# A change to a kernel

A Trainium2 kernel in raw Bass. Each change is traced through the code before it is run; then its result is given, and at the end why.

## The inputs

From the reference program:

~~~python
kernel_name = 'mk_decoder_postln_d1_seqx_r8_835e7f'
~~~

The reference program's inputs, by name, type and shape:

~~~text
x: float32 [8, 256, 128]
ctx_1024: float32 [8, 256, 128]
mask_BxS2_bf1: bool [8, 256]
L0_attn_w_in: float32 [384, 128]
L0_attn_w_out: float32 [128, 128]
L0_attn_beta: float32 [16, 11]
L0_xattn_Wq: float32 [128, 128]
L0_xattn_bq: float32 [128]
L0_xattn_Wk: float32 [128, 128]
L0_xattn_bk: float32 [128]
L0_xattn_Wv: float32 [128, 128]
L0_xattn_bv: float32 [128]
L0_xattn_Wp: float32 [128, 128]
L0_xattn_bp: float32 [128]
L0_ffn_Wr: float32 [128, 8]
L0_ffn_W1: float32 [8, 128, 512]
L0_ffn_W3: float32 [8, 128, 512]
L0_ffn_W2: float32 [8, 512, 128]
~~~

## The kernel

This version passes the check below. Parts that the changes do not touch are left out, as marked.

~~~python
from contextlib import ExitStack
import numpy as np
import concourse.bass as bass
from concourse import mybir
ALU = mybir.AluOpType
ACT = mybir.ActivationFunctionType
AX = mybir.AxisListType
F32 = mybir.dt.float32
BF16 = mybir.dt.bfloat16
U32 = mybir.dt.uint32
U8 = mybir.dt.uint8
P = 128
NB, S, D = 8, 256, 128
T = NB * S
NT = S // P
H, DH = 16, 8
M = 11
SC = float(np.float32(DH ** -0.5))
E, K, F = 8, 2, 512
CAP = 640
CT = CAP // P
FT = F // P
HALF = CAP // 2
ROW = D + 2
NROWS = E * CAP
EPS = 1e-5
CLAMP = 10000.0
FAR = 1.0e6
NOWHERE = 1 << 20
MASKED = 1.0e30
NSLOT = 8
QK_BUFS = 3
X_BUFS = 4
R2 = float(np.sqrt(2.0))
Q_PART = (0, 0, 0, 1, 1, 2)
K_PART = (0, 1, 2, 0, 1, 0)
MASK_ROW = 6 * DH
MAX_ROW = MASK_ROW + 1
C_ID, C_COS, C_SIN, C_TRI, C_BLK, C_SGN, C_IOTA, C_SGNC = 0, 128, 384, 640, 768, 800, 928, 960
NCONST = 961
W_Q, W_KV, W_O, W_XQ, W_XQR, W_XK, W_XKR, W_XV, W_XP = (128 * i for i in (0, 1, 3, 4, 5, 6, 7, 8, 9))
NWA = 128 * 11
# ... lines 43 to 59 left out
def build(nc, x_d, ctx_d, mrow_d, mcol_d, beta_d, wa_d, bias_d, brow_d, wr_d, w1_d, w3_d, w2_d, const_d, dest_d,
          rows_d, out_d):
    ctx = ExitStack()
    with ctx:
        def sb(name, shape, dt=F32):
            return ctx.enter_context(nc.sbuf_tensor(name, shape, dt))
        def sem(name):
            return ctx.enter_context(nc.semaphore(name))
        def dram(name, shape, dt=F32):
            return nc.dram_tensor(name, shape, dt, kind="Internal").ap()
# ... lines 70 to 72 left out
        banks = [ctx.enter_context(nc.psum_tensor(f"bank{i}", [P, 512], F32)) for i in range(2)]
        pairs = [ctx.enter_context(nc.psum_tensor(f"pair{i}", [P, 1024], F32)) for i in range(3)]
        BK = [banks[0][:, :], banks[1][:, :]] + [pairs[i // 2][:, 512 * (i % 2):512 * (i % 2) + 512] for i in range(6)]
        cn = sb("cn", [P, NCONST])
        wa = sb("wa", [P, NWA])
        wr = sb("wr", [P, E])
        bias = sb("bias", [P, 4])
        brow = sb("brow", [P, 2 * D])
        betas = sb("betas", [P, M])
        bm = sb("bm", [P, M, 32])
        mrow8 = sb("mrow8", [NB, S], U8)
        maskb = sb("maskb", [NB, S], BF16)
        mcol8 = sb("mcol8", [P, NB * NT], U8)
        tmask = sb("tmask", [P, NB * NT])
        dest = sb("dest", [P, NB, NT, K], U32)
        idb = sb("idb", [P, P], BF16)
        trib = sb("trib", [P, P], BF16)
        onesb = sb("onesb", [P, P], BF16)
        halfs = sb("halfs", [P, 16])
        zrow = sb("zrow", [P, 4 * ROW])
        ident = cn[:, C_ID:C_ID + P]
        xin = [sb(f"xin{i}", [P, NT, D]) for i in range(X_BUFS)]
        xres = sb("xres", [P, NB, NT, D])
        cin = [sb(f"cin{i}", [P, NT, D]) for i in range(2)]
        xT = sb("xT", [P, S])
        cT = sb("cT", [P, S])
        x1T = sb("x1T", [P, S])
        feat = [sb(f"feat{i}", [P, M, 2, S]) for i in range(2)]
        sq = sb("sq", [P, 2, 2 * S])
        val = [sb(f"val{i}", [P, NT, D]) for i in range(2)]
        kvt = sb("kvt", [P, M, 32])
        wq_ = sb("wcomb", [P, M, 32])
        tmp32 = sb("tmp32", [P, 3, 32])
        wbd = [sb(f"wbd{i}", [P, M, P]) for i in range(2)]
        oT = sb("oT", [P, S])
        ypre = sb("ypre", [P, NT, D])
# ... lines 109 to 113 left out
        rc = sb("rc", [P, 2, S])
        rs = sb("rs", [P, 2, S])
        rsum = sb("rsum", [P, 2, S])
        rr = sb("rr", [P, 2, S])
        parts = [sb(f"parts{i}", [P, 3, 2, S], BF16) for i in range(2)]
# ... lines 119 to 155 left out
        def carve(tile, at, n):
            return tile[:, :, :, :].rearrange("p a b c -> p (a b c)")[:, at:at + n]
# ... lines 158 to 165 left out
        def spare(tile, at):
            f32 = tile[:, :, :].rearrange("p h s -> p (h s)").bitcast(F32)
            return f32[:, at * 4 * D:(at + 1) * 4 * D].rearrange("p (t d) -> p t d", d=D)
        yl = [[spare(qb[0], 2 * i + k) for k in range(K)] for i in range(2)]
        fin = [spare(qb[1], i) for i in range(2)]
        st6d = sb("st6d", [P, 16, 6])
        mvd = sb("mvd", [P, 16, 2])
        ved = sb("ved", [P, 16])
        rstdd = sb("rstdd", [P, 16])
        names = {}
        def s_(name):
            if name not in names:
                names[name] = sem(name)
            return names[name]
        par = lambda b: b % 2
        LAG = 2
        A_STEPS = range(-2, NB + LAG)
        block = ctx.enter_context(nc.Block())
        @block.sync
        def _(sp):
            def load_x(b):
                if b >= X_BUFS:
                    sp.wait_ge(s_("x1_sum"), b - X_BUFS + 1)
                sp.dma_start(xin[b % X_BUFS][:, :, :], x_d[b * S:(b + 1) * S, :].rearrange("(t p) d -> p t d", p=P)) \
                    .then_inc(s_(f"x_in{b % X_BUFS}"), 16)
            def load_c(b):
                if b >= 2:
                    sp.wait_ge(s_("cT_mm"), b - 1)
                sp.dma_start(cin[par(b)][:, :, :], ctx_d[b * S:(b + 1) * S, :].rearrange("(t p) d -> p t d", p=P)) \
                    .then_inc(s_(f"c_in{par(b)}"), 16)
            def store_parts(b):
                sp.wait_ge(s_("rope_hi"), b + 1)
                sp.wait_ge(s_("rope_mid"), b + 1)
                sp.wait_ge(s_("rope_lo"), b + 1)
                sp.dma_start(parts_d[:, b], parts[par(b)][:, :, :, :]).then_inc(s_(f"parts_out{par(b)}"), 16)
            load_x(0)
            sp.dma_start(cn[:, :], const_d).then_inc(s_("const_in"), 16)
# ... lines 203 to 248 left out
            def put_max(b):
                sp.wait_ge(s_("mT_ev"), b + 1)
                sp.wait_ge(s_("m_mm"), NSLOT * (b + 1))
                for r in range(3):
                    sp.dma_start(qb[b % QK_BUFS][MAX_ROW + r:MAX_ROW + r + 1, :, :], mT[par(b)][H * r:H * r + H, :]) \
                        .then_inc(s_(f"max_put{b % QK_BUFS}"), 16)
# ... lines 255 to 260 left out
            def load_w(e):
                if e >= 2:
                    sp.wait_ge(s_("ye_mm"), CT * (e - 1))
                sm = s_(f"w_in{par(e)}")
                sp.dma_start(w1[par(e)], w1_d[e]).then_inc(sm, 16)
                sp.dma_start(w3[par(e)], w3_d[e]).then_inc(sm, 16)
                sp.dma_start(w2[par(e)][:, :, :], w2_d[e].rearrange("(f p) d -> p f d", p=P)).then_inc(sm, 16)
            def load_xe(e):
                if e >= 2:
                    sp.wait_ge(s_(f"ye_out{par(e)}"), 16 * CT * (e // 2))
                sp.dma_start(xe[par(e)], xe_d[e * CAP:(e + 1) * CAP, :].rearrange("(c p) r -> p c r", p=P)) \
                    .then_inc(s_(f"xe_in{par(e)}"), 16)
# ... lines 273 to 283 left out
            def load_y(c):
                for k in range(K):
                    r = k * T + c * 4 * P
                    sp.dma_start(yl[par(c)][k][:, :, :], yb_d[r:r + 4 * P, :].rearrange("(t p) d -> p t d", p=P)) \
                        .then_inc(s_(f"y_in{par(c)}"), 16)
# ... lines 289 to 299 left out
            sp.wait_ge(s_("out_done1"), 32)
            sp.wait_ge(s_("xe_cleared"), 16 * (NROWS // (4 * P)))
            sp.wait_ge(s_("y_cleared"), 16 * (K * T // (4 * P)))
        @block.tensor
        def _(pe):
            b_T, b_Q, b_KV, b_V2, b_ST, b_O, b_R1, b_R2 = BK
            def mm(out, lhsT, rhs, start=True, stop=True):
                return pe.matmul(out, lhsT, rhs, start=start, stop=stop)
            def transposes(i):
                if 0 <= i + 2 < NB:
                    b = i + 2
                    pe.wait_ge(s_(f"x_in{b % X_BUFS}"), 16 * (b // X_BUFS + 1))
                    if b == 0:
                        pe.wait_ge(s_("const_in"), 16)
                    else:
                        pe.wait_ge(s_("xT_ev"), b)
                    if b >= 3 + LAG:
                        pe.wait_ge(s_("cT_ev"), b - 2 - LAG)
                    for t in range(NT):
                        ins = pe.transpose(b_T[:, t * P:(t + 1) * P], xin[b % X_BUFS][:, t, :], ident)
                    ins.then_inc(s_("xT_mm"), 1)
                if 0 <= i - LAG < NB:
                    b = i - LAG
                    pe.wait_ge(s_(f"c_in{par(b)}"), 16 * (b // 2 + 1))
                    pe.wait_ge(s_("xT_ev"), min(NB, b + LAG + 3))
                    if b >= 1:
                        pe.wait_ge(s_("cT_ev"), b)
                    for t in range(NT):
                        ins = pe.transpose(b_T[:, 256 + t * P:256 + (t + 1) * P], cin[par(b)][:, t, :], ident)
                    ins.then_inc(s_("cT_mm"), 1)
                    pe.wait_ge(s_("x1_done"), NT * (b + 1))
                    pe.wait_ge(s_("y_clip"), 2 * min(NB, b + LAG + 2))
                    for t in range(NT):
                        ins = pe.transpose(b_Q[:, t * P:(t + 1) * P], xres[:, b, t, :], ident)
                    ins.then_inc(s_("x1T_mm"), 1)
            def out_features(b, ms):
                if ms[0] == 0:
                    pe.wait_ge(s_("wbd_set"), 4 * (b + 1))
                    pe.wait_ge(s_("f_dve"), 4 * (b + 1))
                    pe.wait_ge(s_("f_pool"), 2 * (b + 1))
                    pe.wait_ge(s_("f8"), b + 1)
                    if b >= 1:
                        pe.wait_ge(s_("oT_ev"), b)
                for m in ms:
                    ins = mm(b_O[:, 0:S], wbd[par(b)][:, m, :], feat[par(b)][:, m, 0, :], m == 0, m == M - 1)
                if ms[-1] == M - 1:
                    ins.then_inc(s_("out_mm"), 1)
            def key_value(b):
                pe.wait_ge(s_("f_dve"), 4 * (b + 1))
                pe.wait_ge(s_("f_pool"), 2 * (b + 1))
                pe.wait_ge(s_("f8"), b + 1)
                pe.wait_ge(s_("val_ev"), b + 1)
                if b >= 1:
# ... lines 353 to 359 left out
            def project(b):
                pe.wait_ge(s_("xT_ev"), b + 1)
                if b == 0:
                    pe.wait_ge(s_("wa_in"), 16)
                if b >= 2 + LAG:
                    pe.wait_ge(s_("x1T_ev"), b - 1 - LAG)
                if b >= 1:
                    pe.wait_ge(s_("y_clip"), 2 * b)
                    pe.wait_ge(s_("val_ev"), b)
                mm(b_Q[:, 0:S], wa[:, W_Q:W_Q + D], xT[:, :])
                for t in range(NT):
                    ins = mm(b_KV[:, t * 256:(t + 1) * 256], xT[:, t * P:(t + 1) * P], wa[:, W_KV:W_KV + 2 * D])
                ins.then_inc(s_("qkv_mm"), 1)
            def rope_project(b):
                pe.wait_ge(s_("cT_ev"), b + 1)
                pe.wait_ge(s_("x1_sum"), min(NB, b + LAG))
                if b == 0:
                    pe.wait_ge(s_("rot_signs"), 2)
                for t in range(NT):
                    ins = mm(b_V2[:, t * P:(t + 1) * P], cT[:, t * P:(t + 1) * P], wa[:, W_XV:W_XV + D])
                ins.then_inc(s_("v2_mm"), 1)
                if b >= 1:
                    pe.wait_ge(s_("rope_mul"), 4 * b)
                mm(b_R1[:, S:2 * S], wa[:, W_XK:W_XK + D], cT[:, :])
                mm(b_R2[:, S:2 * S], wa[:, W_XKR:W_XKR + D], cT[:, :])
                pe.wait_ge(s_("x1T_ev"), b + 1)
                mm(b_R1[:, 0:S], wa[:, W_XQ:W_XQ + D], x1T[:, :])
                mm(b_R2[:, 0:S], wa[:, W_XQR:W_XQR + D], x1T[:, :]).then_inc(s_("rope_mm"), 1)
            def out_project(b):
                pe.wait_ge(s_("oT_ev"), b + 1)
                if b >= 1:
                    pe.wait_ge(s_("x1_sum"), b)
                if b >= LAG:
                    pe.wait_ge(s_("v2_ev"), b - LAG + 1)
                for t in range(NT):
                    ins = mm(b_V2[:, t * P:(t + 1) * P], oT[:, t * P:(t + 1) * P], wa[:, W_O:W_O + D])
                ins.then_inc(s_("y_mm"), 1)
            for i in A_STEPS:
                transposes(i)
                if 0 <= i < NB:
                    out_features(i, list(range(0, 5)))
                if 0 <= i + 1 < NB:
                    key_value(i + 1)
                if 0 <= i < NB:
                    out_features(i, list(range(5, M)))
                if 0 <= i + 2 < NB:
                    project(i + 2)
                if 0 <= i - LAG < NB:
                    rope_project(i - LAG)
                if 0 <= i < NB:
                    out_project(i)
            od, gb = BK[0], BK[1]
            m_pair, e_pair = pairs[0:2], pairs[2]
            def m_slot(n):
                b, k = divmod(n, NSLOT)
                c, hq = divmod(k, 4)
                if n == 0:
                    pe.wait_ge(s_("rope_mul"), 4 * NB)
                    pe.wait_ge(s_("v2_ev"), NB)
                    pe.wait_ge(s_("x1_sum"), NB)
# ... lines 420 to 428 left out
            def max_transpose(b):
                pe.wait_ge(s_("nm_done"), b + 1)
                g_free(("mt", b))
                for c in range(NT):
                    ins = pe.transpose(gb[0:3 * H, :].bitcast(BF16)[:, c * P:(c + 1) * P],
                                       nm[:, c, :, :].rearrange("p r h -> p (r h)"), idb[:, :])
                ins.then_inc(s_("mT_mm"), 1)
            def e_slot(n):
                b, k = divmod(n, NSLOT)
                hq, kc = divmod(k, 2)
                if k == 0:
                    pe.wait_ge(s_(f"max_put{b % QK_BUFS}"), 48 * (b // QK_BUFS + 1))
                if n >= 1:
                    pe.wait_ge(s_("exp_done"), n)
                for g in range(4):
                    h = 4 * hq + g
                    ins = mm(e_pair[:, g * S:(g + 1) * S], kb[b % QK_BUFS][:, h, kc * P:(kc + 1) * P],
                             qb[b % QK_BUFS][:, h, :])
                ins.then_inc(s_("e_mm"), 1)
# ... lines 448 to 463 left out
            def g_free(use):
                if last[0] is not None:
                    name, c = last[0]
                    pe.wait_ge(s_(readers[name][0]), readers[name][1] * (c + 1))
                last[0] = use
            def wp(b):
                pe.wait_ge(s_("odn_done"), b + 1)
                g_free(("wp", b))
                for t in range(NT):
                    for tt in range(2):
                        ins = mm(gb[:, t * P:(t + 1) * P], odn[:, tt * S + t * P:tt * S + (t + 1) * P],
                                 wa[:, W_XP + tt * D:W_XP + (tt + 1) * D], tt == 0, tt == 1)
                ins.then_inc(s_("wp_mm"), 1)
            def x2_transpose(b):
                pe.wait_ge(s_("x2_done"), NT * (b + 1))
                g_free(("x2t", b))
                for t in range(NT):
                    ins = pe.transpose(gb[:, t * P:(t + 1) * P], x2[:, b, t, :], ident)
                ins.then_inc(s_("x2T_mm"), 1)
            def logits(b):
                pe.wait_ge(s_("x2T_ev"), b + 1)
                g_free(("log", b))
                for t in range(NT):
                    ins = mm(gb[:, t * E:(t + 1) * E], x2T[:, t * P:(t + 1) * P], wr[:, :])
                ins.then_inc(s_("lg_mm"), 1)
# ... lines 489 to 519 left out
            def xe_transpose(e):
                pe.wait_ge(s_(f"xe_in{par(e)}"), 16 * (e // 2 + 1))
                if e == 0:
                    pe.wait_ge(s_("pm_done"), NB)
                else:
                    pe.wait_ge(s_("xeT_ev"), 2 * e)
                for c in range(CT):
                    ins = pe.transpose(BK[c // 4][:, (c % 4) * P:(c % 4 + 1) * P], xe[par(e)][:, c, 0:D], ident)
                    if c >= 3:
                        ins.then_inc(s_("xeT_mm"), 1)
# ... lines 530 to 542 left out
            def down(e):
                pe.wait_ge(s_("hid_done"), 2 * FT * (e + 1))
                for c in range(CT):
                    if c % 4 == 0 and e >= 1:
                        pe.wait_ge(s_("ye_ev"), CT * e - (1 if c == 0 else 0))
                    o = pairs[2][:, c * P:(c + 1) * P]
                    for f in range(FT):
                        ins = mm(o, hid[par(e)][:, f, c * P:(c + 1) * P], w2[par(e)][:, f, :], f == 0, f == FT - 1)
                    ins.then_inc(s_("ye_mm"), 1)
            xe_transpose(0)
            for e in range(E):
                hidden(e)
                if e + 1 < E:
                    xe_transpose(e + 1)
                down(e)
        @block.scalar
        def _(act):
            b_T, b_Q, b_KV, b_V2, b_ST, b_O, b_R1, b_R2 = BK
            for i in A_STEPS:
                if 0 <= i + 2 < NB:
                    b = i + 2
                    act.wait_ge(s_("xT_mm"), b + 1)
                    if b >= 1:
                        act.wait_ge(s_("qkv_mm"), b)
                    act.copy(xT[:, :], b_T[:, 0:S]).then_inc(s_("xT_ev"), 1)
                if 0 <= i - LAG < NB:
                    b = i - LAG
                    act.wait_ge(s_("cT_mm"), b + 1)
                    if b >= 1:
                        act.wait_ge(s_("rope_mm"), b)
                    act.copy(cT[:, :], b_T[:, S:2 * S]).then_inc(s_("cT_ev"), 1)
                    act.wait_ge(s_("x1T_mm"), b + 1)
                    act.copy(x1T[:, :], b_Q[:, 0:S]).then_inc(s_("x1T_ev"), 1)
                if 0 <= i < NB:
                    act.wait_ge(s_("out_mm"), i + 1)
                    if i >= 1:
                        act.wait_ge(s_("y_mm"), i)
                    act.copy(oT[:, :], b_O[:, 0:S]).then_inc(s_("oT_ev"), 1)
                if 0 <= i + 2 < NB:
                    b = i + 2
                    act.wait_ge(s_("qkv_mm"), b + 1)
                    act.wait_ge(s_("y_clip"), 2 * (b + 1))
                    act.copy(val[par(b)][:, :, :],
                             b_KV.rearrange("p (t k n) -> p t k n", t=NT, k=2)[:, :, 1, :]).then_inc(s_("val_ev"), 1)
                    fq = feat[par(b)]
                    act.activation(sq[:, 0, :], fq[:, 1].rearrange("p a s -> p (a s)"), ACT.Square, scale=0.5) \
                        .then_inc(s_("sq2"), 1)
                if 0 <= i - LAG < NB:
                    b = i - LAG
                    act.wait_ge(s_("rope_sum"), b + 1)
                    if b >= 2:
                        act.wait_ge(s_(f"parts_out{par(b)}"), 16 * (b // 2))
                    act.copy(parts[par(b)][:, 0], rsum[:, :, :]).then_inc(s_("rope_hi"), 1)
                if 0 <= i + 2 < NB:
                    b = i + 2
                    fq = feat[par(b)]
                    act.wait_ge(s_("t2"), b + 1)
                    act.activation(sq[:, 1, :], fq[:, 2].rearrange("p a s -> p (a s)"), ACT.Square, scale=R2) \
                        .then_inc(s_("sq4"), 1)
                    act.wait_ge(s_("t4"), b + 1)
                    act.activation(fq[:, 8].rearrange("p a s -> p (a s)"), fq[:, 4].rearrange("p a s -> p (a s)"),
                                   ACT.Square, scale=R2).then_inc(s_("f8"), 1)
                if 0 <= i - LAG < NB:
                    b = i - LAG
                    act.wait_ge(s_("rope_r"), b + 1)
                    act.copy(parts[par(b)][:, 1], rr[:, :, :]).then_inc(s_("rope_mid"), 1)
                if 0 <= i + 1 < NB:
                    b = i + 1
                    act.wait_ge(s_("w_done"), b + 1)
                    for g in range(4):
                        act.copy(wbd[par(b)][32 * g:32 * g + 32, :, 32 * g:32 * g + 32], wq_[32 * g:32 * g + 32, :, :]) \
                            .then_inc(s_("wbd_set"), 1)
            gb = BK[1]
            for n in range(NSLOT * (NB + 3)):
                b, k = divmod(n, NSLOT)
                if k == 1 and 0 <= b - 1 < NB:
                    c = b - 1
                    act.wait_ge(s_("mT_mm"), c + 1)
                    if c >= QK_BUFS:
                        act.wait_ge(s_(f"max_put{c % QK_BUFS}"), 48 * (c // QK_BUFS))
                    if c >= 2:
                        act.wait_ge(s_(f"max_put{(c - 2) % QK_BUFS}"), 48 * ((c - 2) // QK_BUFS + 1))
                    act.copy(mT[par(c)][:, :], gb[0:3 * H, :].bitcast(BF16)[:, 0:S]).then_inc(s_("mT_ev"), 1)
                m = n - 12
                if 0 <= m < NSLOT * NB:
# ... lines 628 to 632 left out
                if k == 2 and 0 <= b - 3 < NB:
                    c = b - 3
                    act.wait_ge(s_("x2T_mm"), c + 1)
                    act.copy(x2T[:, :], gb[:, 0:S]).then_inc(s_("x2T_ev"), 1)
                if k == 5 and 0 <= b - 3 < NB:
                    c = b - 3
                    act.wait_ge(s_("dv_done"), c + 1)
                    act.activation(ev[:, :], dv[:, :], ACT.Exp).then_inc(s_("ev_done"), 1)
            for e in range(E):
                def take_xeT(e):
                    act.wait_ge(s_("xeT_mm"), 2 * e + 1)
                    act.copy(xeT[par(e)][:, 0:4 * P], BK[0][:, :]).then_inc(s_("xeT_ev"), 1)
                    act.wait_ge(s_("xeT_mm"), 2 * e + 2)
                    act.copy(xeT[par(e)][:, 4 * P:CAP], BK[1][:, 0:P]).then_inc(s_("xeT_ev"), 1)
                if e == 0:
                    take_xeT(0)
# ... lines 649 to 658 left out
        def _(dve):
# ... lines 660 to 662 left out
            def link(ins):
                chain[0] += 1
                ins.then_inc(s_("dve_chain"), 1)
                dve.wait_ge(s_("dve_chain"), chain[0])
            def keep(ins):
                chain[0] += 1
                ins.then_inc(s_("dve_chain"), 1)
                return chain[0]
            def need(at):
                dve.wait_ge(s_("dve_chain"), at)
# ... lines 673 to 688 left out
            link(ts(bias[:, 2:4], bias[:, 2:4], sc, None, ALU.mult))
            link(ts(betas[:, 1:2], betas[:, 1:2], SC * SC, None, ALU.mult))
            link(ts(betas[:, 6:7], betas[:, 6:7], 2.0, None, ALU.mult))
            link(ts(betas[:, 10:11], betas[:, 10:11], 2.0, None, ALU.mult))
            for m in range(M):
                ins = ts(bm[:, m, :], cn[:, C_BLK:C_BLK + 32], betas[:, m:m + 1], None, ALU.mult)
            link(ins)
            link(ts(tmask[:, :], mcol8[:, :], 1.0, None, ALU.mult))
            ts(maskb[:, :], mrow8[:, :], -1.0, MASKED, ALU.add, ALU.mult).then_inc(s_("maskb_set"), 1)
            def clip(b):
                dve.wait_ge(s_("qkv_mm"), b + 1)
                y = feat[par(b)]
                ts(y[:, 1, 0, :], b_Q[:, 0:S], 1.0 / SC, -1.0 / SC, ALU.min, ALU.max).then_inc(s_("y_clip"), 1)
                ts(y[:, 1, 1, :].rearrange("p (t n) -> p t n", t=NT),
                   b_KV.rearrange("p (t k n) -> p t k n", t=NT, k=2)[:, :, 0, :],
                   1.0 / SC, -1.0 / SC, ALU.min, ALU.max).then_inc(s_("y_clip"), 1)
            def fl(b, m):
                return feat[par(b)][:, m].rearrange("p a s -> p (a s)")
            def features_low(b):
                dve.wait_ge(s_("sq2"), b + 1)
                dve.wait_ge(s_("y_clip"), 2 * (b + 1))
                ts(fl(b, 2), sq[:, 0, :], -1.0, None, ALU.add).then_inc(s_("t2"), 1)
            def features_mid(b):
                dve.wait_ge(s_("t2"), b + 1)
                stt(fl(b, 3), fl(b, 1), 2 * SC, fl(b, 2), ALU.mult, ALU.mult).then_inc(s_("f_dve"), 1)
                dve.wait_ge(s_("sq4"), b + 1)
                ts(fl(b, 4), sq[:, 1, :], -1.0, None, ALU.add).then_inc(s_("t4"), 1)
                dve.wait_ge(s_("t4"), b + 1)
                stt(fl(b, 5), fl(b, 1), 2 * SC, fl(b, 4), ALU.mult, ALU.mult).then_inc(s_("f_dve"), 1)
                stt(fl(b, 7), fl(b, 3), 2.0, fl(b, 4), ALU.mult, ALU.mult).then_inc(s_("f_dve"), 1)
                dve.wait_ge(s_("f8"), b + 1)
                stt(fl(b, 9), fl(b, 1), 2 * SC, fl(b, 8), ALU.mult, ALU.mult).then_inc(s_("f_dve"), 1)
            def combine(b):
                dve.wait_ge(s_("kv_mm"), b + 1)
                dve.transpose(kvt[:, :, :].rearrange("p j v -> p (j v)"), b_ST[:, 0:32 * M]).then_inc(s_("kvt_ev"), 1)
                dve.wait_ge(s_("kvt_ev"), b + 1)
                k = lambda j: kvt[:, j, :]
                w = lambda j: wq_[:, j, :]
                a3 = keep(stt(k(3), k(1), -SC, k(3), ALU.mult, ALU.add))
                a7 = keep(tt(k(7), k(7), k(5), ALU.subtract))
                keep(tt(k(8), k(8), k(0), ALU.subtract))
                a6 = keep(stt(k(6), k(6), 2.0, k(2), ALU.mult, ALU.subtract))
                a9 = keep(stt(k(9), k(1), -2.0 * SC, k(9), ALU.mult, ALU.add))
                need(a7)
                keep(tt(k(5), k(5), k(3), ALU.subtract))
                a7 = keep(stt(k(7), k(1), -SC, k(7), ALU.mult, ALU.add))
                need(a6)
# ... lines 736 to 740 left out
                if b >= 1:
                    dve.wait_ge(s_("wbd_set"), 4 * b)
                link(tt(wq_[:, :, :], kvt[:, :, :], bm[:, :, :], ALU.mult))
                v, y, x = tmp32[:, 0, :], tmp32[:, 1, :], tmp32[:, 2, :]
# ... lines 745 to 750 left out
                need(b7)
                keep(tt(w(5), w(5), w(7), ALU.subtract))
                need(bx)
                keep(stt(w(2), x, -0.5, w(2), ALU.mult, ALU.add))
                keep(tt(w(6), w(6), w(10), ALU.subtract))
                need(by)
                keep(stt(w(1), y, -SC, w(1), ALU.mult, ALU.add))
                keep(tt(w(0), w(0), w(8), ALU.subtract))
                need(chain[0])
                dve.tensor_copy(tmp32[:, 0, 0:1], w(0)[:, 0:1]).then_inc(s_("w_done"), 1)
            def rope(b):
                dve.wait_ge(s_("v2_mm"), b + 1)
                tt(v2[:, b].rearrange("p t n -> p (t n)").rearrange("p (t n) -> p t n", t=NT),
                   b_V2[:, 0:S].rearrange("p (t n) -> p t n", t=NT),
                   brow[:, None, 0:D].to_broadcast([P, NT, D]), ALU.add).then_inc(s_("v2_ev"), 1)
                dve.wait_ge(s_("rope_mm"), b + 1)
                for w in range(2):
                    for bank, table, off, dst in ((b_R1, C_COS, 0, rc), (b_R2, C_SIN, 2, rs)):
                        stt(dst[:, w, :], bank[:, w * S:(w + 1) * S], bias[:, off + w:off + w + 1],
                            cn[:, table:table + S], ALU.add, ALU.mult).then_inc(s_("rope_mul"), 1)
                dve.wait_ge(s_("rope_mul"), 4 * (b + 1))
                if b >= 1:
                    dve.wait_ge(s_("rope_r"), b)
                tt(rsum[:, :, :], rc[:, :, :], rs[:, :, :], ALU.add).then_inc(s_("rope_sum"), 1)
            def rope_low(b):
                dve.wait_ge(s_("rope_mid"), b + 1)
                tt(parts[par(b)][:, 2], rr[:, :, :], parts[par(b)][:, 1], ALU.subtract).then_inc(s_("rope_lo"), 1)
            def norm_stats(src, st, mvt, done):
                for t in range(NT):
                    at = keep(dve.bn_stats(st[:, t, :], src[:, t, :]))
                need(at)
                for t in range(NT):
                    dve.bn_aggr(mvt[:, t, :], st[:, t, :]).then_inc(s_(done), 1)
            def norm1(b):
                dve.wait_ge(s_("y_mm"), b + 1)
                tt(ypre[:, :, :], b_V2[:, 0:S].rearrange("p (t n) -> p t n", t=NT), xin[b % X_BUFS][:, :, :], ALU.add) \
                    .then_inc(s_("x1_sum"), 1)
                dve.wait_ge(s_("x1_sum"), b + 1)
                norm_stats(ypre, st6, mv, "mv1")
            def norm1_end(b):
                dve.wait_ge(s_("rstd1"), b + 1)
                for t in range(NT):
                    ts(xres[:, b, t, :], ypre[:, t, :], mv[:, t, 0:1], rstd[:, t:t + 1], ALU.subtract, ALU.mult) \
                        .then_inc(s_("x1_done"), 1)
            for i in A_STEPS:
                if 0 <= i + 1 < NB:
                    combine(i + 1)
                if 0 <= i + 2 < NB:
                    clip(i + 2)
                if 0 <= i - LAG < NB:
                    rope(i - LAG)
                if 0 <= i + 2 < NB:
                    features_low(i + 2)
                    features_mid(i + 2)
                if 0 <= i < NB:
                    norm1(i)
                if 0 <= i - LAG < NB:
                    rope_low(i - LAG)
                if 0 <= i < NB:
                    norm1_end(i)
            od, gb = BK[0], BK[1]
            def row_max(n):
                b, k = divmod(n, NSLOT)
                c, hq = divmod(k, 4)
                dve.wait_ge(s_("m_mm"), n + 1)
                dve.tensor_reduce(mx[par(b)][:, c, 4 * hq:4 * hq + 4],
                                  pairs[n % 2][:, :].rearrange("p (g s) -> p g s", g=4), AX.X, ALU.max) \
                    .then_inc(s_("max_done"), 1)
            def split_max(b):
                dve.wait_ge(s_("max_done"), NSLOT * (b + 1))
                if b >= 1:
                    dve.wait_ge(s_("mT_mm"), b)
                m = mx[par(b)][:, :, :]
                link(ts(nm[:, :, 0, :], m, -1.0, None, ALU.mult))
                link(stt(mr[:, :, :], m, -1.0, nm[:, :, 0, :], ALU.mult, ALU.subtract))
                link(dve.tensor_copy(nm[:, :, 1, :], mr[:, :, :]))
                tt(nm[:, :, 2, :], mr[:, :, :], nm[:, :, 1, :], ALU.subtract).then_inc(s_("nm_done"), 1)
            def normalise(b):
                dve.wait_ge(s_("pv_mm"), NSLOT * (b + 1))
                dve.transpose(ot[:, :, :].rearrange("p a c -> p (a c)"), od).then_inc(s_("od_read"), 1)
                dve.wait_ge(s_("od_read"), b + 1)
                link(dve.reciprocal(rden[:, :, :], ot[:, :, 16:18]))
                link(tt(on[:, :, 0:16].rearrange("p a (j d) -> p a j d", j=2),
                        ot[:, :, 0:16].rearrange("p a (j d) -> p a j d", j=2),
                        rden[:, :, :, None].to_broadcast([P, 16, 2, DH]), ALU.mult))
                if b >= 1:
                    dve.wait_ge(s_("wp_mm"), b)
                dve.transpose(odn[:, :], on[:, :, :].rearrange("p a c -> p (a c)")).then_inc(s_("odn_done"), 1)
            def norm2(b):
                dve.wait_ge(s_("wp_mm"), b + 1)
                tt(u1[:, :, :], gb[:, 0:S].rearrange("p (t n) -> p t n", t=NT),
                   brow[:, None, D:2 * D].to_broadcast([P, NT, D]), ALU.add).then_inc(s_("u1_done"), 1)
                dve.wait_ge(s_("u1_done"), b + 1)
                for t in range(NT):
                    at = keep(stt(x2p[:, t, :], u1[:, t, :], tmask[:, b * NT + t:b * NT + t + 1], xres[:, b, t, :],
                                  ALU.mult, ALU.add))
                need(at)
                norm_stats(x2p, st6b, mvb, "mv2")
            def norm2_end(b):
                dve.wait_ge(s_("rstd2"), b + 1)
                for t in range(NT):
                    ts(x2[:, b, t, :], x2p[:, t, :], mvb[:, t, 0:1], rstdb[:, t:t + 1], ALU.subtract, ALU.mult) \
                        .then_inc(s_("x2_done"), 1)
            def route(b):
# ... lines 855 to 861 left out
                if b >= 1:
                    dve.wait_ge(s_("w_all"), b)
                tt(dv[:, :], v8[:, :, 1], v8[:, :, 0], ALU.subtract).then_inc(s_("dv_done"), 1)
                for t in range(NT):
                    at = keep(dve.max_index(i8[:, t, :], v8[:, t, :], lg[:, t, :]))
# ... lines 867 to 872 left out
                if b >= 1:
                    dve.wait_ge(s_("pos_mm"), b)
                tt(ohs[:, :, :], oh[:, :, 0, :], oh[:, :, 1, :], ALU.add).then_inc(s_("ohs_done"), 1)
            def place(b):
                dve.wait_ge(s_("pos_mm"), b + 1)
# ... lines 878 to 886 left out
                if b >= 2:
                    dve.wait_ge(s_(f"rows_out{par(b)}"), 16 * NT * K * (b // 2))
                tt(slot[par(b)][:, :], slf[:, :], over[:, :], ALU.add).then_inc(s_("slot_done"), 1)
                dve.wait_ge(s_("ev_done"), b + 1)
                link(ts(ev1[:, :], ev[:, :], 1.0, 1e-12, ALU.add, ALU.add))
# ... lines 892 to 910 left out
            def hid_mul(n):
                e, r = divmod(n, 2 * FT)
                f, half = divmod(r, 2)
                dve.wait_ge(s_("silu_done"), n + 1)
                if r == 0 and e >= 2:
                    dve.wait_ge(s_("ye_mm"), CT * (e - 1))
                tt(hid[par(e)][:, f, half * HALF:(half + 1) * HALF], sil[n % 2], pairs[n % 2][:, 512:512 + HALF],
                   ALU.mult).then_inc(s_("hid_done"), 1)
            def take_y(e):
                for c in range(CT):
                    dve.wait_ge(s_("ye_mm"), CT * e + (4 if c < 4 else CT))
                    if c == 0 and e >= 2:
                        dve.wait_ge(s_(f"ye_out{par(e)}"), 16 * CT * (e // 2))
                    ts(ye[par(e)][:, c, :], pairs[2][:, c * P:(c + 1) * P], xe[par(e)][:, c, D:D + 1], None, ALU.mult) \
                        .then_inc(s_("ye_ev"), 1)
# ... lines 926 to 931 left out
            for c in range(4):
                dve.wait_ge(s_(f"y_in{par(c)}"), 32 * (c // 2 + 1))
                if c >= 2:
                    dve.wait_ge(s_(f"out_done{par(c)}"), 16)
                tt(fin[par(c)][:, :, :], yl[par(c)][0][:, :, :], yl[par(c)][1][:, :, :], ALU.add).then_inc(s_("y_sum"), 1)
                dve.wait_ge(s_("y_sum"), c + 1)
                link(tt(fin[par(c)][:, :, :], fin[par(c)][:, :, :],
# ... lines 939 to 945 left out
                for t in range(4):
                    ts(fin[par(c)][:, t, :], fin[par(c)][:, t, :], mvd[:, 4 * c + t, 0:1],
                       rstdd[:, 4 * c + t:4 * c + t + 1], ALU.subtract, ALU.mult).then_inc(s_("fin_done"), 1)
        @block.gpsimd
        def _(pool):
            tt, ts = pool.tensor_tensor, pool.tensor_scalar
            def copy(out, src):
                return ts(out, src, 1.0, 0.0, ALU.mult, ALU.add)
            pool.memset(zrow[:, :], 0.0).then_inc(s_("zrow_set"), 1)
            pool.wait_ge(s_("zrow_set"), 1)
            pool.memset(zrow[:, :].rearrange("p (r n) -> p r n", r=4)[:, :, D + 1].bitcast(U32), NOWHERE) \
                .then_inc(s_("zrow_set"), 1)
            pool.memset(halfs[:, :], -0.5).then_inc(s_("halfs_set"), 1)
            for i in range(QK_BUFS):
                for tile in (qb[i], kb[i]):
                    pool.memset(tile[:, :, :].rearrange("p h s -> p (h s)").bitcast(U32), 0) \
                        .then_inc(s_("qk_cleared"), 1)
            for i in range(2):
                pool.memset(vp[i][:, :, :, :], 0.0).then_inc(s_("vp_const"), 1)
            pool.wait_ge(s_("vp_const"), 2)
            for i in range(2):
                for j in range(2):
                    pool.memset(vp[i][:, :, :, :].rearrange("p c (u j g) n -> p (c u) j g n", u=2, j=2)
                                [:, :, j, :, 16 + j:17 + j], 1.0).then_inc(s_("vp_const"), 1)
            pool.wait_ge(s_("halfs_set"), 1)
            def rsqrt(b, count, dst_v, mvt, dst, sem_mv, name, at, n):
                pool.wait_ge(s_(sem_mv), count)
                ts(dst_v, mvt, EPS, None, ALU.add).then_inc(s_("var_eps"), 1)
                at[0] += 1
                pool.wait_ge(s_("var_eps"), at[0])
                tt(dst, dst_v, halfs[:, 0:n], ALU.pow).then_inc(s_(name), 1)
            at = [0]
            def fl(b, m):
                return feat[par(b)][:, m].rearrange("p a s -> p (a s)")
            for i in A_STEPS:
                if 0 <= i + 2 < NB:
                    b = i + 2
                    pool.wait_ge(s_("t4"), b + 1)
                    tt(fl(b, 6), fl(b, 2), fl(b, 4), ALU.mult).then_inc(s_("f_pool"), 1)
                if 0 <= i - LAG < NB:
                    b = i - LAG
                    pool.wait_ge(s_("rope_hi"), b + 1)
                    if b >= 1:
                        pool.wait_ge(s_("rope_lo"), b)
                    tt(rr[:, :, :], rsum[:, :, :], parts[par(b)][:, 0], ALU.subtract).then_inc(s_("rope_r"), 1)
                if 0 <= i + 2 < NB:
                    b = i + 2
                    pool.wait_ge(s_("f8"), b + 1)
                    tt(fl(b, 10), fl(b, 2), fl(b, 8), ALU.mult).then_inc(s_("f_pool"), 1)
                if 0 <= i < NB:
                    rsqrt(i, NT * (i + 1), ve[:, :], mv[:, :, 1], rstd[:, :], "mv1", "rstd1", at, NT)
            pool.wait_ge(s_("xe_cleared"), 16 * (NROWS // (4 * P)))
            for n in range(NSLOT * (NB + 3)):
                b, k = divmod(n, NSLOT)
                if k == 0 and 0 <= b < NB:
                    pool.wait_ge(s_("v2_ev"), b + 1)
                    if b == 0:
                        pool.wait_ge(s_("vp_const"), 6)
                    if b >= 2:
                        pool.wait_ge(s_("pv_mm"), NSLOT * (b - 1))
                    src = v2[:, b].rearrange("p c (u j g d) -> p (c u) j g d", u=2, j=2, g=4)
                    dst = vp[par(b)][:, :, :, :].rearrange("p c (u j g) n -> p (c u) j g n", u=2, j=2)
                    for j in range(2):
                        copy(dst[:, :, j, :, DH * j:DH * j + DH], src[:, :, j]).then_inc(s_("vp_set"), 1)
                if k == 7 and 0 <= b - 2 < NB:
                    c = b - 2
                    rsqrt(c, NT * (c + 1), veb[:, :], mvb[:, :, 1], rstdb[:, :], "mv2", "rstd2", at, NT)
                if k == 1 and 0 <= b - 3 < NB:
# ... lines 1014 to 1017 left out
                    for k_ in range(K):
                        copy(xp[par(c)][:, :, k_, 0:D], x2[:, c]).then_inc(s_("xp_set"), 1)
                    pool.tensor_copy(xp[par(c)][:, :, :, D + 1].bitcast(U32), dest[:, c]).then_inc(s_("xp_set"), 1)
                if k == 4 and 0 <= b - 3 < NB:
                    c = b - 3
                    pool.wait_ge(s_("ohs_done"), c + 1)
                    if c == 0:
                        pool.wait_ge(s_("cnt_done"), 1)
                    tt(ohsum[:, :], ohs[:, 0, :], ohs[:, 1, :], ALU.add).then_inc(s_("ohsum"), 1)
                    pool.wait_ge(s_("ohsum"), c + 1)
                    if c >= 1:
                        pool.wait_ge(s_("pos_mm"), c)
                    tt(cnt[par(c + 1)][:, :], cnt[par(c)][:, :], ohsum[:, :], ALU.add).then_inc(s_("cnt_next"), 1)
                if k == 6 and 0 <= b - 3 < NB:
                    c = b - 3
# ... lines 1033 to 1052 left out
def kernel(**inputs):
# ... lines 1054 to 1067 left out
    bias = _np.stack([bq, bk, bq[swap], bk[swap]], axis=1)
# ... lines 1069 to 1081 left out
    args = [nc.dram_tensor(k, v.shape, _mybir.dt.from_np(v.dtype), kind="ExternalInput").ap() for k, v in arrays.items()]
    out = nc.dram_tensor("out", (T, D), F32, kind="ExternalOutput").ap()
# ... lines 1084 to 1087 left out
~~~

## The check

Each version is built for the chip and then run in the instruction-level simulator with its race detector on. The run must end, and the outputs must be finite and agree with the reference within bounds. A version can fail by a data race, a semaphore race, a deadlock, NaN or inf, wrong values, a read of memory that it has not written, or a refusal by the build. The simulator fills memory that was never written with NaN and refuses most reads of bytes that still belong to an earlier tile.

## Change 1, to the kernel above

~~~diff
--- before.py
+++ after.py
@@ -89,6 +89,7 @@
         trib = sb("trib", [P, P], BF16)
         onesb = sb("onesb", [P, P], BF16)
         halfs = sb("halfs", [P, 16])
+        minus1 = sb("minus1", [P, 1])
         zrow = sb("zrow", [P, 4 * ROW])
         ident = cn[:, C_ID:C_ID + P]
         xin = [sb(f"xin{i}", [P, NT, D]) for i in range(X_BUFS)]
@@ -178,8 +179,10 @@
                 names[name] = sem(name)
             return names[name]
         par = lambda b: b % 2
+        def fl(b, m):
+            return feat[par(b)][:, m].rearrange("p a s -> p (a s)")
         LAG = 2
-        A_STEPS = range(-2, NB + LAG)
+        A_STEPS = range(-3, NB + LAG)
         block = ctx.enter_context(nc.Block())
         @block.sync
         def _(sp):
@@ -306,8 +309,8 @@
             def mm(out, lhsT, rhs, start=True, stop=True):
                 return pe.matmul(out, lhsT, rhs, start=start, stop=stop)
             def transposes(i):
-                if 0 <= i + 2 < NB:
-                    b = i + 2
+                if 0 <= i + 3 < NB:
+                    b = i + 3
                     pe.wait_ge(s_(f"x_in{b % X_BUFS}"), 16 * (b // X_BUFS + 1))
                     if b == 0:
                         pe.wait_ge(s_("const_in"), 16)
@@ -318,15 +321,18 @@
                     for t in range(NT):
                         ins = pe.transpose(b_T[:, t * P:(t + 1) * P], xin[b % X_BUFS][:, t, :], ident)
                     ins.then_inc(s_("xT_mm"), 1)
-                if 0 <= i - LAG < NB:
-                    b = i - LAG
+                if 0 <= i + 1 - LAG < NB:
+                    b = i + 1 - LAG
                     pe.wait_ge(s_(f"c_in{par(b)}"), 16 * (b // 2 + 1))
-                    pe.wait_ge(s_("xT_ev"), min(NB, b + LAG + 3))
+                    pe.wait_ge(s_("xT_ev"), min(NB, b + LAG + 1))
                     if b >= 1:
                         pe.wait_ge(s_("cT_ev"), b)
                     for t in range(NT):
                         ins = pe.transpose(b_T[:, 256 + t * P:256 + (t + 1) * P], cin[par(b)][:, t, :], ident)
                     ins.then_inc(s_("cT_mm"), 1)
+            def x1_transpose(i):
+                if 0 <= i + 1 - LAG < NB:
+                    b = i + 1 - LAG
                     pe.wait_ge(s_("x1_done"), NT * (b + 1))
                     pe.wait_ge(s_("y_clip"), 2 * min(NB, b + LAG + 2))
                     for t in range(NT):
@@ -395,7 +401,6 @@
                     ins = mm(b_V2[:, t * P:(t + 1) * P], oT[:, t * P:(t + 1) * P], wa[:, W_O:W_O + D])
                 ins.then_inc(s_("y_mm"), 1)
             for i in A_STEPS:
-                transposes(i)
                 if 0 <= i < NB:
                     out_features(i, list(range(0, 5)))
                 if 0 <= i + 1 < NB:
@@ -406,6 +411,8 @@
                     project(i + 2)
                 if 0 <= i - LAG < NB:
                     rope_project(i - LAG)
+                transposes(i)
+                x1_transpose(i)
                 if 0 <= i < NB:
                     out_project(i)
             od, gb = BK[0], BK[1]
@@ -559,34 +566,28 @@
         def _(act):
             b_T, b_Q, b_KV, b_V2, b_ST, b_O, b_R1, b_R2 = BK
             for i in A_STEPS:
-                if 0 <= i + 2 < NB:
-                    b = i + 2
-                    act.wait_ge(s_("xT_mm"), b + 1)
-                    if b >= 1:
-                        act.wait_ge(s_("qkv_mm"), b)
-                    act.copy(xT[:, :], b_T[:, 0:S]).then_inc(s_("xT_ev"), 1)
-                if 0 <= i - LAG < NB:
-                    b = i - LAG
-                    act.wait_ge(s_("cT_mm"), b + 1)
-                    if b >= 1:
-                        act.wait_ge(s_("rope_mm"), b)
-                    act.copy(cT[:, :], b_T[:, S:2 * S]).then_inc(s_("cT_ev"), 1)
-                    act.wait_ge(s_("x1T_mm"), b + 1)
-                    act.copy(x1T[:, :], b_Q[:, 0:S]).then_inc(s_("x1T_ev"), 1)
                 if 0 <= i < NB:
                     act.wait_ge(s_("out_mm"), i + 1)
                     if i >= 1:
                         act.wait_ge(s_("y_mm"), i)
                     act.copy(oT[:, :], b_O[:, 0:S]).then_inc(s_("oT_ev"), 1)
+                if 0 <= i + 1 < NB:
+                    b = i + 1
+                    act.wait_ge(s_("w_done"), b + 1)
+                    for g in range(4):
+                        act.copy(wbd[par(b)][32 * g:32 * g + 32, :, 32 * g:32 * g + 32], wq_[32 * g:32 * g + 32, :, :]) \
+                            .then_inc(s_("wbd_set"), 1)
                 if 0 <= i + 2 < NB:
                     b = i + 2
                     act.wait_ge(s_("qkv_mm"), b + 1)
                     act.wait_ge(s_("y_clip"), 2 * (b + 1))
+                    act.activation(sq[:, 0, :], fl(b, 1), ACT.Square, scale=0.5).then_inc(s_("sq2"), 1)
                     act.copy(val[par(b)][:, :, :],
                              b_KV.rearrange("p (t k n) -> p t k n", t=NT, k=2)[:, :, 1, :]).then_inc(s_("val_ev"), 1)
-                    fq = feat[par(b)]
-                    act.activation(sq[:, 0, :], fq[:, 1].rearrange("p a s -> p (a s)"), ACT.Square, scale=0.5) \
-                        .then_inc(s_("sq2"), 1)
+                    act.wait_ge(s_("sq2"), b + 1)
+                    if b == 0:
+                        act.wait_ge(s_("halfs_set"), 2)
+                    act.activation(fl(b, 2), sq[:, 0, :], ACT.Identity, bias=minus1[:, :]).then_inc(s_("t2"), 1)
                 if 0 <= i - LAG < NB:
                     b = i - LAG
                     act.wait_ge(s_("rope_sum"), b + 1)
@@ -595,23 +596,38 @@
                     act.copy(parts[par(b)][:, 0], rsum[:, :, :]).then_inc(s_("rope_hi"), 1)
                 if 0 <= i + 2 < NB:
                     b = i + 2
-                    fq = feat[par(b)]
                     act.wait_ge(s_("t2"), b + 1)
-                    act.activation(sq[:, 1, :], fq[:, 2].rearrange("p a s -> p (a s)"), ACT.Square, scale=R2) \
-                        .then_inc(s_("sq4"), 1)
+                    act.activation(sq[:, 1, :], fl(b, 2), ACT.Square, scale=R2).then_inc(s_("sq4"), 1)
+                if 0 <= i + 3 < NB:
+                    b = i + 3
+                    act.wait_ge(s_("xT_mm"), b + 1)
+                    if b >= 2 + LAG:
+                        act.wait_ge(s_("cT_mm"), b - 1 - LAG)
+                    if b >= 1:
+                        act.wait_ge(s_("qkv_mm"), b)
+                    act.copy(xT[:, :], b_T[:, 0:S]).then_inc(s_("xT_ev"), 1)
+                if 0 <= i + 2 < NB:
+                    b = i + 2
+                    act.wait_ge(s_("sq4"), b + 1)
+                    act.activation(fl(b, 4), sq[:, 1, :], ACT.Identity, bias=minus1[:, :]).then_inc(s_("t4"), 1)
+                if 0 <= i + 1 - LAG < NB:
+                    b = i + 1 - LAG
+                    act.wait_ge(s_("cT_mm"), b + 1)
+                    if b >= 1:
+                        act.wait_ge(s_("rope_mm"), b)
+                    act.copy(cT[:, :], b_T[:, S:2 * S]).then_inc(s_("cT_ev"), 1)
+                if 0 <= i + 2 < NB:
+                    b = i + 2
                     act.wait_ge(s_("t4"), b + 1)
-                    act.activation(fq[:, 8].rearrange("p a s -> p (a s)"), fq[:, 4].rearrange("p a s -> p (a s)"),
-                                   ACT.Square, scale=R2).then_inc(s_("f8"), 1)
+                    act.activation(fl(b, 8), fl(b, 4), ACT.Square, scale=R2).then_inc(s_("f8"), 1)
+                if 0 <= i + 1 - LAG < NB:
+                    b = i + 1 - LAG
+                    act.wait_ge(s_("x1T_mm"), b + 1)
+                    act.copy(x1T[:, :], b_Q[:, 0:S]).then_inc(s_("x1T_ev"), 1)
                 if 0 <= i - LAG < NB:
                     b = i - LAG
                     act.wait_ge(s_("rope_r"), b + 1)
                     act.copy(parts[par(b)][:, 1], rr[:, :, :]).then_inc(s_("rope_mid"), 1)
-                if 0 <= i + 1 < NB:
-                    b = i + 1
-                    act.wait_ge(s_("w_done"), b + 1)
-                    for g in range(4):
-                        act.copy(wbd[par(b)][32 * g:32 * g + 32, :, 32 * g:32 * g + 32], wq_[32 * g:32 * g + 32, :, :]) \
-                            .then_inc(s_("wbd_set"), 1)
             gb = BK[1]
             for n in range(NSLOT * (NB + 3)):
                 b, k = divmod(n, NSLOT)
@@ -702,17 +718,10 @@
                 ts(y[:, 1, 1, :].rearrange("p (t n) -> p t n", t=NT),
                    b_KV.rearrange("p (t k n) -> p t k n", t=NT, k=2)[:, :, 0, :],
                    1.0 / SC, -1.0 / SC, ALU.min, ALU.max).then_inc(s_("y_clip"), 1)
-            def fl(b, m):
-                return feat[par(b)][:, m].rearrange("p a s -> p (a s)")
-            def features_low(b):
-                dve.wait_ge(s_("sq2"), b + 1)
+            def features_mid(b):
                 dve.wait_ge(s_("y_clip"), 2 * (b + 1))
-                ts(fl(b, 2), sq[:, 0, :], -1.0, None, ALU.add).then_inc(s_("t2"), 1)
-            def features_mid(b):
                 dve.wait_ge(s_("t2"), b + 1)
                 stt(fl(b, 3), fl(b, 1), 2 * SC, fl(b, 2), ALU.mult, ALU.mult).then_inc(s_("f_dve"), 1)
-                dve.wait_ge(s_("sq4"), b + 1)
-                ts(fl(b, 4), sq[:, 1, :], -1.0, None, ALU.add).then_inc(s_("t4"), 1)
                 dve.wait_ge(s_("t4"), b + 1)
                 stt(fl(b, 5), fl(b, 1), 2 * SC, fl(b, 4), ALU.mult, ALU.mult).then_inc(s_("f_dve"), 1)
                 stt(fl(b, 7), fl(b, 3), 2.0, fl(b, 4), ALU.mult, ALU.mult).then_inc(s_("f_dve"), 1)
@@ -764,17 +773,12 @@
                    b_V2[:, 0:S].rearrange("p (t n) -> p t n", t=NT),
                    brow[:, None, 0:D].to_broadcast([P, NT, D]), ALU.add).then_inc(s_("v2_ev"), 1)
                 dve.wait_ge(s_("rope_mm"), b + 1)
+                if b >= 1:
+                    dve.wait_ge(s_("rope_sum"), b)
                 for w in range(2):
                     for bank, table, off, dst in ((b_R1, C_COS, 0, rc), (b_R2, C_SIN, 2, rs)):
                         stt(dst[:, w, :], bank[:, w * S:(w + 1) * S], bias[:, off + w:off + w + 1],
                             cn[:, table:table + S], ALU.add, ALU.mult).then_inc(s_("rope_mul"), 1)
-                dve.wait_ge(s_("rope_mul"), 4 * (b + 1))
-                if b >= 1:
-                    dve.wait_ge(s_("rope_r"), b)
-                tt(rsum[:, :, :], rc[:, :, :], rs[:, :, :], ALU.add).then_inc(s_("rope_sum"), 1)
-            def rope_low(b):
-                dve.wait_ge(s_("rope_mid"), b + 1)
-                tt(parts[par(b)][:, 2], rr[:, :, :], parts[par(b)][:, 1], ALU.subtract).then_inc(s_("rope_lo"), 1)
             def norm_stats(src, st, mvt, done):
                 for t in range(NT):
                     at = keep(dve.bn_stats(st[:, t, :], src[:, t, :]))
@@ -800,13 +804,9 @@
                 if 0 <= i - LAG < NB:
                     rope(i - LAG)
                 if 0 <= i + 2 < NB:
-                    features_low(i + 2)
                     features_mid(i + 2)
                 if 0 <= i < NB:
                     norm1(i)
-                if 0 <= i - LAG < NB:
-                    rope_low(i - LAG)
-                if 0 <= i < NB:
                     norm1_end(i)
             od, gb = BK[0], BK[1]
             def row_max(n):
@@ -956,6 +956,7 @@
             pool.memset(zrow[:, :].rearrange("p (r n) -> p r n", r=4)[:, :, D + 1].bitcast(U32), NOWHERE) \
                 .then_inc(s_("zrow_set"), 1)
             pool.memset(halfs[:, :], -0.5).then_inc(s_("halfs_set"), 1)
+            pool.memset(minus1[:, :], -1.0).then_inc(s_("halfs_set"), 1)
             for i in range(QK_BUFS):
                 for tile in (qb[i], kb[i]):
                     pool.memset(tile[:, :, :].rearrange("p h s -> p (h s)").bitcast(U32), 0) \
@@ -975,9 +976,13 @@
                 pool.wait_ge(s_("var_eps"), at[0])
                 tt(dst, dst_v, halfs[:, 0:n], ALU.pow).then_inc(s_(name), 1)
             at = [0]
-            def fl(b, m):
-                return feat[par(b)][:, m].rearrange("p a s -> p (a s)")
             for i in A_STEPS:
+                if 0 <= i - LAG < NB:
+                    b = i - LAG
+                    pool.wait_ge(s_("rope_mul"), 4 * (b + 1))
+                    if b >= 1:
+                        pool.wait_ge(s_("rope_r"), b)
+                    tt(rsum[:, :, :], rc[:, :, :], rs[:, :, :], ALU.add).then_inc(s_("rope_sum"), 1)
                 if 0 <= i + 2 < NB:
                     b = i + 2
                     pool.wait_ge(s_("t4"), b + 1)
@@ -994,6 +999,10 @@
                     tt(fl(b, 10), fl(b, 2), fl(b, 8), ALU.mult).then_inc(s_("f_pool"), 1)
                 if 0 <= i < NB:
                     rsqrt(i, NT * (i + 1), ve[:, :], mv[:, :, 1], rstd[:, :], "mv1", "rstd1", at, NT)
+                if 0 <= i - LAG < NB:
+                    b = i - LAG
+                    pool.wait_ge(s_("rope_mid"), b + 1)
+                    tt(parts[par(b)][:, 2], rr[:, :, :], parts[par(b)][:, 1], ALU.subtract).then_inc(s_("rope_lo"), 1)
             pool.wait_ge(s_("xe_cleared"), 16 * (NROWS // (4 * P)))
             for n in range(NSLOT * (NB + 3)):
                 b, k = divmod(n, NSLOT)
~~~

### Trace

1. Hunks in order.
- `minus1` [P,1] fp32 is added.
- `fl` moves to the outer scope, and `A_STEPS` starts at -3.
- PE `transposes(i)`: xT batch i+3 and cT batch i-1 go into `b_T`. The cT wait becomes `xT_ev >= min(NB, b+LAG+1)`.
- `x1_transpose(i)`: batch i-1 goes into `b_Q`. Both calls move behind `rope_project`.
- ACT is reordered: `oT`, `wbd`, `sq2`/`val`/`t2`, `rope_hi`, `sq4`, xT(i+3), `t4`, cT(i-1), `f8`, x1T(i-1), `rope_mid`. `fl(b,2)` and `fl(b,4)` are now written by ACT.
- DVE loses `features_low`, `t4`, `rsum` and `rope_low`; `rope` gains a wait on `rope_sum`.
- Pool gains a memset, `rsum` and the `rope_lo` subtraction.

2. `b_T` holds xT in columns 0:256 and cT in 256:512, one bank. Can PE write cT while ACT reads xT? At i=1, PE transposes xT(3+1=4), then cT(0) after `xT_ev >= 3`, which does not cover xT(4). But ACT's xT(4) copy has b=4 >= 2+LAG, so it waits `cT_mm >= 1`, i.e. cT(0). At i=3, xT(6) waits `cT_mm >= 3`, and cT(2) is the third. At i=0, xT(3) has no cT beside it. Earlier xT copies: at i=1, `xT_ev >= 3` leaves out xT(3), the fourth, but the xT(4) transposes issued just ahead wait `xT_ev >= 4`. From i=5 no xT is transposed: cT(4) waits `xT_ev >= 7`, while xT(7), transposed at i=4, needs count 8.

3. That last point needs following: at i=5, does anything order PE's cT(4) after ACT's read of xT(7)? `pe.wait_ge(s_("xT_ev"), min(NB, b + LAG + 1))` gives 7 for b=4. PE passes earlier, in the same step, `project(7)`, whose first line waits `xT_ev >= 8`. So the read is finished. At i=6, b=5 gives 8 directly. Closed by `pe.wait_ge(s_("xT_ev"), b + 1)`.

4. The reverse: xT(i+3) writes `b_T` while ACT reads cT(i-2)? At i=2, b=5 waits `cT_ev >= 1`, cT(0). At i=4, b=7 waits 3, cT(2). Consecutive cT tiles wait `cT_ev >= b`. Closed.

5. `b_Q`: `project(i+2)` writes it, clip reads it, x1T(i-1) overwrites it, ACT reads that. At i=2, project(4) waits `x1T_ev >= 1`, x1T(0), made at i=1. At i=1, project(3) has no predecessor x1T. x1T(1) at i=2 waits `y_clip >= 2*min(8,5)=10`, both clips of batches 0 to 4, exactly clip(4). At i=6 project is gone; `rope_project(4)` waits `x1T_ev >= 5` before x1_transpose writes batch 5. At i=8, rope_project(6) waits 7. Closed.

6. SBUF destinations. xT(i+3) overwrites what project(i+2) read: `qkv_mm >= i+3`. cT(i-1) waits `rope_mm >= i-1`, all rope matmuls through batch i-2. x1T(i-1) comes later on ACT behind that wait, so the old x1T is no longer read. `x1_done >= 2i` covers batch i-1 in `xres`. `wbd(i+1)` replaces wbd of i-1, and the preceding `out_mm >= i+1` covers it. No overwrite is open.

7. New ACT feature writes. Who last used `fl(b,2)` and `fl(b,4)` two batches back? For b=i+2 that is batch i: DVE, Pool, ACT and PE. ACT's `out_mm >= i+1` follows PE's waits on `f_dve`, `f_pool` and `f8` for batch i. The `sq2` result is read after an explicit `sq2` wait, and `sq4` and `t4` likewise; the Trainium skill warns of same-engine read-after-write, and each such pair has its semaphore. Overwriting `sq[:,0]` follows last step's wait on `t2`; `sq[:,1]` follows its `t4` wait. Values: Identity of sq plus -1 equals the removed add; the affine is one fp32 FMA.

8. `minus1` is written by Pool's memset, second increment of `halfs_set`; ACT waits 2 at b=0, before the first read. Pool's own wait for 1 can only be met by the earlier halfs memset, since both increments come from the one engine; moreover the preceding `vp_const >= 2` wait follows later memsets on that queue. The skill states a strict FIFO per Q7 core, with completion gating the increment on all cores. A [P,1] pointer bias is a legal ACTIVATE operand.

9. Pool rope work. Operands `rc`, `rs`, `rsum`, `rr`, `parts` are SBUF, never PSUM. `rsum(b)` waits `rope_mul >= 4(b+1)`, so for b=0 four products. Its old readers are Pool's rr and ACT's `rope_hi`; `rope_r >= b` covers both because rr waited `rope_hi`. DVE overwrites `rc`/`rs` after `rope_sum >= b`. rr(b) waits `rope_lo >= b`, which itself waited `rope_mid`. `rope_lo` writes parts after `rope_hi(b)`, which waited for the `parts_out` store. Each Q7 core works on its own partitions, so no cross-core reading arises. `store_parts` still waits all three semaphores.

10. Removed DVE waits. `rope_mul` and `rope_r` served the sum that left; `sq2`, `sq4` and `rope_mid` served operations that left. Clip's rewrite of `fl(b,1)` versus ACT's sq2 of b-2: DVE had waited `t2` of that batch, which follows `sq2`. Safe.

11. Is there a cycle in a middle step, i=3? PE: out_features(3) needs wbd(3) from ACT step 2; key_value(4) needs features from step 2 (its rest is left out); project(5) needs xT(5) from step 2; rope_project(1) needs cT(1), x1T(1) from step 2 and x1_sum 3. Then xT(6), cT(2), x1T(2), which needs clip(5), then out_project(3). ACT: oT, wbd(4) after combine(4), val(5), then rope_hi(1) after Pool's rsum(1), after DVE's rope(1). xT(6) needs only PE's cT(2). t4(5) frees DVE and Pool; f8(5) comes after cT(2) and frees the remainder. Pool's rr(1) follows f6(5), and ACT's rope_mid(1) comes after f8, so no ring. rsqrt(3) waits norm1(3), which waits out_project(3); rope_lo(1) follows. No cycle.

12. Ends. i=-3 transposes and evacuates xT(0); project(0) follows at -2. At i=8 cT(7) and x1T(7) run; at i=9 rope_project(7) runs with `x1_sum >= 8`. All counts reach NB. Phase two's `b_T` and `b_Q` reuse follows `rope_mul >= 32`, implying cT_ev and x1T_ev 8.

13. SP: load_x(i+3) needs `x1_sum >= i`, step i-1; load_c(i-1) needs `cT_mm >= i-2`. Both are met earlier. The loop ordering these against `store_parts` is left out, so a queue-head block there cannot be traced.

14. Forecast: pass. The riskiest access is PE's cT write beside xT in `b_T`, closed by ACT's `cT_mm >= b - 1 - LAG` wait and, for xT(7), by project(7)'s `xT_ev` wait. The unseen SP loop order is the remaining risk, as a deadlock.

Verdict before the run: it passes the check (chance of passing: 83 in 100).

### Result

The version failed with a data race.

~~~text
RaceCondition: Single-core race (core 0)
READ(feat0) without proper synchronization with prior op WRITE(feat0) which is DVE instruction #31, but this READ is only synchronized with DVE instructions through #30.
Prior Instruction I-3313 : DVE TensorScalarPtr wait:S[t2]>=1 out=[dt.float32@feat0_set+1536:[[5632, 128], [1, 512]]] in=[dt.float32@feat0_set+512:[[5632, 128], [1, 512]], 0.7071067690849304, dt.float32@feat0_set+1024:[[5632, 128], [1, 512]]] op0=AluOpType.mult reverse0=False op1=AluOpType.mult reverse1=False apply_transpose=False is_tensor_scalar_addr=False is_scalar_tensor_tensor=True is_tensor_tensor_scan=False negate_second_output=False  update:S[f_dve]++1
Current Instruction I-3316 : DVE TensorScalarPtr out=[dt.float32@feat0_set+3584:[[5632, 128], [1, 512]]] in=[dt.float32@feat0_set+1536:[[5632, 128], [1, 512]], 2, dt.float32@feat0_set+2048:[[5632, 128], [1, 512]]] op0=AluOpType.mult reverse0=False op1=AluOpType.mult reverse1=False apply_transpose=False is_tensor_scalar_addr=False is_scalar_tensor_tensor=True is_tensor_tensor_scan=False negate_second_output=False  update:S[f_dve]++1
~~~

## Trying a fix

The message names two DVE instructions on `feat0`. I-3313, the prior one, waits `t2` >= 1 and writes offset +1536: `stt(fl(b, 3), ...)` for batch 0. I-3316, the current one, reads +1536 and +2048 and writes +3584: `stt(fl(b, 7), fl(b, 3), 2.0, fl(b, 4), ...)`. DVE is synchronized only through its #30, while the write of feature 3 is #31. Before the change, `t4` was signalled by DVE's own add, issued after feature 3, so waiting for it also proved feature 3 complete. Now ACT makes `t4` without waiting for feature 3. Moving that producer and deleting the DVE add set off the race. A repair needs a completion wait on feature 3. Feature 3 is increment 4*b + 1 of `f_dve`. Placed before feature 7, the wait leaves feature 5 unheld. Features 5 and 9 read `fl(b, 1)`, covered by `y_clip`, and ACT's tiles, so they lack the slip.

~~~diff
--- before.py
+++ after.py
@@ -725,4 +725,5 @@
                 dve.wait_ge(s_("t4"), b + 1)
                 stt(fl(b, 5), fl(b, 1), 2 * SC, fl(b, 4), ALU.mult, ALU.mult).then_inc(s_("f_dve"), 1)
+                dve.wait_ge(s_("f_dve"), 4 * b + 1)
                 stt(fl(b, 7), fl(b, 3), 2.0, fl(b, 4), ALU.mult, ALU.mult).then_inc(s_("f_dve"), 1)
                 dve.wait_ge(s_("f8"), b + 1)
~~~

Each batch adds four `f_dve` increments, all from DVE, so 4*b + 1 is reached exactly by feature 3 of batch b. Feature 5's increment is uncounted but comes after the counted ones on the same engine, as with `keep` and `need`. Feature 3 is already issued, so no cycle arises, and no memory is added. The Pool rope work already has its semaphores. A second fault in SP order or aliases left out remains possible, but a pass is likely. Chance of passing: 85 in 100.

The patched version passed the check.

The run confirms that the repaired chain in `features_mid` passes; it was not run on a chip. The patch cures the fault at its reader and keeps every part of the change. It gives up only the issue of `fl(b, 7)` before feature 3 has completed, an overlap the kernel before the change did not have either. Placed ahead of `fl(b, 5)`, the same wait would also serve, holding that instruction too.

## Why change 1 failed

The deciding rule, in the Trainium skill's Vector engine page, is that DVE program order does not make a same-engine read-after-write safe. Before the change these lines were protected only indirectly: `dve.wait_ge(s_("t4"), b + 1)` waited for a DVE instruction issued after the `fl(b, 3)` write.

That page also says one intervening DVE op removed the stale reads it measured, and `fl(b, 5)` intervenes. So a chip may well read correctly here, but that is a measurement and not a guarantee, and the added wait makes the order certain.

The trace in hindsight. Step 10 stopped short. Its sentence "`sq2`, `sq4` and `rope_mid` served operations that left" is true of the removed waits, but the step never asked what the surviving `t4` wait had also covered. Step 7 applied the same-engine read-after-write warning only to the ACT pairs and left the DVE chain in `features_mid` untested. Step 14 was therefore false in its forecast, and in naming the unseen SP loop order as the remaining risk.

The diff prints the evidence: the DVE line ending `.then_inc(s_("t4"), 1)` is deleted and an ACT line with that increment is added. Listing the DVE reads in `features_mid` with the engine that signals each would have shown the bare one.

The `b_T` and `b_Q` counts in steps 2 to 5 hold. The deadlock risk left in step 13 did not appear in the run of the patched version.

To carry over. When an instruction and its increment move to another engine, check each remaining wait on that semaphore for earlier writes of the old engine that it also covered, and see that each later same-engine read of them that is left uncovered comes after a wait that covers the write.
